# A change to a kernel

A Trainium2 kernel in raw Bass for eight cores. Each change is traced through the code before it is run; then its result is given, and at the end why.

## The inputs

The reference program's inputs, by name, type and shape, before any split over the cores:

~~~text
x: float32 [2, 512, 512]
ctx_2048: float32 [2, 1024, 512]
pos_BxS2: int32 [2, 1024]
itok_BxS_4096_4607: int32 [2, 512]
L0_xattn_Wq: float32 [2048, 512]
L0_xattn_Wk: float32 [512, 512]
L0_xattn_Wv: float32 [512, 512]
L0_xattn_Wo: float32 [512, 2048]
L0_xattn_q_norm_w: float32 [128]
L0_xattn_k_norm_w: float32 [128]
L0_ffn_gate_w: float32 [8, 512]
L0_ffn_w1: float32 [8, 352, 512]
L0_ffn_w2: float32 [8, 512, 352]
L0_ffn_w3: float32 [8, 352, 512]
L0_ffn_sw1: float32 [352, 512]
L0_ffn_sw2: float32 [512, 352]
L0_ffn_sw3: float32 [352, 512]
L0_ffn_expert_bias: float32 [8]
~~~

## The kernel

This version passes the check below. Parts that the changes do not touch are left out, as marked.

~~~python
from contextlib import ExitStack
import numpy as np
from concourse import mybir
F32, F32R, BF16, I32 = mybir.dt.float32, mybir.dt.float32r, mybir.dt.bfloat16, mybir.dt.int32
ACT, ALU, AX = mybir.ActivationFunctionType, mybir.AluOpType, mybir.AxisListType
CORES = 8
P = 128
B, S, D = 2, 512, 512
CTX = 1024
H, KVH, HD = 16, 4, 128
REP = H // KVH
DC = D // P
XB, CB = S // P, CTX // P
KT = XB + CB
KEYS = CTX + S
CHUNK = 512
KC = KEYS // CHUNK
PER_CHUNK = CHUNK // P
SCALE = 1.0 / float(np.sqrt(np.float32(HD)))
RMS_EPS, LN_EPS = 1e-6, 1e-5
HALF = HD // 2
E, TOP_K, F = 8, 2, 352
NF = -(-F // P)
FP = NF * P
W_EXP = 2 * DC * FP + NF * D
OWN = 3
X_TILES = (OWN, KT - 3, KT - 2, KT - 1)
C_TILES = tuple(i for i in range(KT) if i not in X_TILES)
LAST = KT - 1
SLOT = {i: (2 if i in (OWN, LAST) else i % 2 if i < OWN else (i - 1) % 2) for i in range(KT)}
BEFORE = {i: max((j for j in range(i) if SLOT[j] == SLOT[i]), default=None) for i in range(KT)}
PROJ = [
    ("k", 0), ("k", 1), ("v", 0), ("v", 1), ("k", 2), ("k", 3), ("v", 2), ("v", 3), ("q", 0), ("v", 4), ("k", 4),
    ("k", 5), ("v", 5), ("k", 6), ("k", 7), ("v", 6), ("q", 1), ("k", 8), ("v", 7), ("q", 2), ("v", 8), ("k", 9),
    ("q", 3), ("k", 10), ("k", 11), ("v", 9), ("v", 10), ("v", 11),
]
UNIT = {}
for _p in PROJ:
    if _p[0] != "v":
        UNIT[_p] = len(UNIT)
NU = len(UNIT)
FIRST_MAXIMA = [((0, 4), (h, h + 1)) for h in range(REP)] + [((4, 8), (h, h + 1)) for h in range(REP)] + [
    (tiles, heads) for tiles in ((8, 10), (10, KT)) for heads in ((0, 2), (2, 4))]
NMAX = KC * REP
assert len(FIRST_MAXIMA) == NMAX
X_FREE = 8
MAXIMA_IN = (2, 2, 1, 2, 0, 1, 2, 2)
MAXIMA = {kt: tuple(range(sum(MAXIMA_IN[:kt]), sum(MAXIMA_IN[:kt + 1]))) for kt in range(KT)}
STEPS = KVH * KT
RING = 3
ANGLE_PARTS = (slice(0, 2), slice(2, 6), slice(6, KT))
WARM_UP = 9
KEEP_WARM = 11
KEEP_WARM_COPY = 2
SW_PIECES = 2 * DC + NF
SW_AT = {(1, 9): 0, (1, 10): 1, (1, 11): 8, (2, 9): 2, (2, 10): 3, (2, 11): 4,
         (3, 1): 5, (3, 2): 6, (3, 3): 7, (3, 5): 9, (3, 7): 10}
SW_ORDER = [SW_AT[at] for at in sorted(SW_AT)]
SW_AFTER = {n: -(-(n + 1) * FP // (2 * REP * P)) if n < 2 * DC else 0 for n in range(SW_PIECES)}
assert sorted(SW_ORDER) == list(range(SW_PIECES))
assert all(g >= SW_AFTER[n] for (g, kt), n in SW_AT.items())
OUT_AT = 3
VEC_SHIFT = ((6, 7, 11), (5, 7, 11), (5, 7, 11), (3, 5, 7, 9))
VEC_STEPS = tuple(g * KT + kt for g in range(KVH) for kt in VEC_SHIFT[g])
MAX_SPREAD = 10
assert min(VEC_SHIFT[0]) >= 5 and all(min(v) >= 2 for v in VEC_SHIFT)
HALVES = tuple(slice(j * D // 2, (j + 1) * D // 2) for j in range(2))
LAST_OUT = tuple((h, slice(0, D), h) for h in range(REP - 1)) + ((REP - 1, HALVES[0], 6), (REP - 1, HALVES[1], 3))
def two_pi_parts():
    left, parts = 2 * np.pi, []
    for _ in range(3):
        e = np.floor(np.log2(left)) - 7
        part = np.floor(left / 2.0 ** e) * 2.0 ** e
        parts.append(float(part))
        left -= part
    return parts + [float(np.float32(left))]
ANGLE_STEPS = 4 + len(two_pi_parts())
def max_part(g, k):
    if g == 0:
        return FIRST_MAXIMA[k]
    c, h = divmod(k, REP)
    return (c * PER_CHUNK, (c + 1) * PER_CHUNK), (h, h + 1)
def max_bank(j):
    return 1 if j < X_FREE else j % 2
def used_count(s):
    g, kt = divmod(s, KT)
    return (KT - 1) * g + max(kt, 1)
def build(nc, x, ctxt, pos, wk, wv, wq, wo, normw, inv_freq, ident, wexp, sw13, sw2, gate, expert_bias, before, out):
    with ExitStack() as top:
        def sem(name):
            return top.enter_context(nc.semaphore(name))
        def sb(name, shape, dt=F32):
            return top.enter_context(nc.sbuf_tensor(name, shape, dt))
        def overlaid(name, shape):
            with nc.sbuf_tensor(name + "_plain", shape, F32) as plain:
                pass
            with nc.sbuf_tensor(name + "_16", shape[:-1] + [2 * shape[-1]], BF16) as short:
                pass
            return plain, sb(name, shape, F32R), short
        KV_G = 4 * KEYS
        kv_plain, kv, kv_16 = overlaid("kv", [P, KVH, KV_G])
# ... lines 102 to 110 left out
        earlier = sb("earlier", [P, E, E])
# ... lines 112 to 133 left out
        WORK = 22912
        work_plain, work, work_16 = overlaid("work", [P, WORK])
        def part(at, n, dt=F32):
            if dt == BF16:
                return work_16[:, 2 * at:2 * (at + n)]
            return (work if dt == F32R else work_plain)[:, at:at + n]
        W = DC * 512
# ... lines 141 to 149 left out
        A_EXPERT_END = at
# ... lines 151 to 179 left out
        acc = part(at, 2 * 512).rearrange("p (j k) -> p j k", j=2)
# ... lines 181 to 189 left out
        W_OUT = REP * D
# ... lines 191 to 194 left out
        EXPERT_AFTER = [-1, -1] + [(2 * W_OUT + (e + 1) * W_EXP // 2 - 1) // KV_G for e in range(E - 2)]
# ... lines 196 to 224 left out
        banks = top.enter_context(nc.psum_tensor("banks", [P, 8, 512], F32))
        ps_p, ps_t, ps_x = [banks[:, j] for j in (0, 1, 4, 5)], [banks[:, j] for j in (2, 3)], banks[:, 6]
        ps_s, ps_acc, ps_o, ps_gr, ps_m = [banks[:, j] for j in range(RING)], banks[:, 3], banks[:, 4], banks[:, 5], \
# ... lines 228 to 248 left out
        wv_low = [sem(f"wv_low{j}") for j in range(2)]
        wq_low = [sem(f"wq_low{j}") for j in range(2)]
        stat_done, mv_done, vare_done, rstd_done = sem("stat_done"), sem("mv_done"), sem("vare_done"), sem("rstd_done")
        xn_done, x_turned = sem("xn_done"), sem("x_turned")
        unit_mm, v_mm = sem("unit_mm"), sem("v_mm")
        kn_copied, squared, rms_eps, rms_done = sem("kn_copied"), sem("squared"), sem("rms_eps"), sem("rms_done")
        direct_done, rot_done = sem("direct_done"), sem("rot_done")
        unit_turned, k_high, k_low, v_high, v_low = (
            sem("unit_turned"), sem("k_high"), sem("k_low"), sem("v_high"), sem("v_low"))
        max_mm, max_done, max_joined, diagm_done = sem("max_mm"), sem("max_done"), sem("max_joined"), sem("diagm_done")
        s_mm, p_done, ph_done, pl_done, pv_mm = sem("s_mm"), sem("p_done"), sem("ph_done"), sem("pl_done"), sem("pv_mm")
        acc_done, sums_mm, inv_done = sem("acc_done"), sem("sums_mm"), sem("inv_done")
        part_sums = sem("part_sums")
        max_spread, max_copied, lowered = sem("max_spread"), sem("max_copied"), sem("lowered")
        sw_high_done, sw_low_done = sem("sw_high_done"), sem("sw_low_done")
        xt_high_done, xt_low_done = sem("xt_high_done"), sem("xt_low_done")
        hs_turned, hs_high_done, hs_low_done = sem("hs_turned"), sem("hs_high_done"), sem("hs_low_done")
        o_copied, out_mm = sem("o_copied"), sem("out_mm")
        x_added, xt_turned, xt_copied, gated, scored = (
            sem("x_added"), sem("xt_turned"), sem("xt_copied"), sem("gated"), sem("scored"))
        scores_scaled, hs_padded = sem("scores_scaled"), sem("hs_padded")
        picking, weighed, wb_mm = sem("picking"), sem("weighed"), sem("wb_mm")
        weight_split, diag_high_done, diag_low_done = sem("weight_split"), sem("diag_high_done"), sem("diag_low_done")
        diag_low_rest = sem("diag_low_rest")
        xe_done, up_mm, silu_done, h_done, down_mm, y_added = (
            sem("xe_done"), sem("up_mm"), sem("silu_done"), sem("h_done"), sem("down_mm"), sem("y_added"))
        def per_head(ap):
            return ap.rearrange("p (h d) -> p h d", d=HD)
        def tile_of(kind, i):
            if kind == "k":
                cols = slice(i * P, (i + 1) * P)
                return kh[:, :, cols], kl[:, :, cols]
            return per_head(q[:, i, 0]), per_head(q[:, i, 1])
        def diagonal(eng, dst, values, n):
            return eng.tensor_tensor(
                dst, idt[:, :].rearrange("p (h k) -> p h k", h=1).broadcast_to([P, n, P]),
                values.rearrange("p (h k) -> p h k", k=1).broadcast_to([P, n, P]), ALU.mult)
        def sw_piece(n):
            if n < 2 * DC:
                return tuple(w[:, n // DC, n % DC] for w in (sws, sw_high, sw_low))
            n -= 2 * DC
            return sw2s[:, n], sw2_high[n], sw2_low[:, n]
        def sums_of(ps):
            return ps.rearrange("p (h k) -> p h k", k=P)[:, :, 0:1].rearrange("p h a -> p (h a)")
        def bank(kind, i):
            return ps_p[PROJ.index((kind, i)) % len(ps_p)]
        def table(kind, i):
            return tabs[:, 2 if kind == "q" else i % 2]
        def tables_made(kind, i):
            return OWN + 2 if kind == "q" else i + 1 + (i > OWN)
        with nc.Block() as block:
            @block.sync
            def _(sp):
                def load_c(j):
                    if j >= 2:
                        sp.wait_ge(st_low, C_TILES[j - 2] + 1)
                    sp.dma_start(craw[:, j % 2], ctxt[j]).then_inc(c_loaded[j % 2], 16)
                def load_wq(g):
                    if g < 2:
                        for done, pieces in ((w_low, DC),) if g == 0 else ((wv_low[0], DC // 2), (wv_low[1], DC // 2)):
                            sp.wait_ge(done, pieces)
                    else:
                        for done in wq_low:
                            sp.wait_ge(done, DC // 2 * (g - 1))
                    sp.dma_start(wraw[g % 2], wq[g]).then_inc(wq_loaded[g % 2], 16)
# ... lines 314 to 343 left out
                for g in range(2):
                    sp.dma_start(wos[:, g], wo[g]).then_inc(wo_loaded[g], 16)
                sp.wait_ge(unit_turned, NU)
                sp.wait_ge(squared, REP * NU)
                sp.wait_ge(x_turned, XB)
                sp.dma_start(sws[:, :, :, :], sw13).then_inc(sw_loaded, 16)
# ... lines 350 to 353 left out
                for j, cols in enumerate(HALVES):
                    sp.wait_ge(y_added, j + 2)
                    sp.dma_start(out[:, cols], xres[:, cols]).then_inc(stored, 16)
                sp.wait_ge(stored, 16 * len(HALVES))
            @block.tensor
            def _(pe):
                def project(kind, i, first=0, last=DC):
                    n = PROJ.index((kind, i))
                    tile = OWN if kind == "q" else i
# ... lines 363 to 400 left out
                def turn(kind, i):
# ... lines 402 to 404 left out
                    if u >= 2:
                        pe.wait_ge(k_low, u - 1)
                    pe.wait_ge(direct_done, u + 1)
                    pe.wait_ge(rot_done, u + 1)
# ... lines 409 to 415 left out
                def turn_x(m):
                    if m == 0:
                        pe.wait_ge(idt_loaded, 16)
                    pe.wait_ge(xn_done, m + 1)
                    if m:
                        pe.wait_ge(st_low, X_TILES[m - 1] + 1)
                    for c in range(DC):
                        cols = slice(c * P, (c + 1) * P)
                        mm = pe.transpose(ps_x[:, cols], xring[:, m % 2, cols], idt[:, :])
                    mm.then_inc(x_turned, 1)
                def maxima(g, k):
                    j = NMAX * g + k
                    (first, last), heads = max_part(g, k)
                    pe.wait_ge(k_high, max(UNIT["k", last - 1], UNIT["q", g]) + 1)
                    if j == X_FREE:
                        pe.wait_ge(st_low, KT)
                    elif j:
                        pe.wait_ge(max_done, j if j < X_FREE else j - 1)
                    n = (last - first) * P
                    for h in range(*heads):
                        at = (h - heads[0]) * n
                        mm = pe.matmul(ps_m[max_bank(j)][:, at:at + n], q[:, g, 0, h * P:(h + 1) * P],
                                       kh[:, g, first * P:last * P], start=True, stop=True)
                    mm.then_inc(max_mm, 1)
                def scores(s):
                    g, kt = divmod(s, KT)
                    if s == 0:
                        pe.wait_ge(kn_copied, REP * NU)
                        pe.wait_ge(k_low, UNIT["q", 0] + 1)
                    elif s == 1:
                        pe.wait_ge(v_low, KT - 2)
                    elif s == 2:
                        pe.wait_ge(k_low, NU - 1)
                    else:
                        pe.wait_ge(k_low, NU)
                        pe.wait_ge(ph_done, s - RING + 1)
                    keys = slice(kt * P, (kt + 1) * P)
                    pe.matmul(ps_s[s % RING], kh[:, g, keys], q[:, g, 0], start=True, stop=False)
                    pe.matmul(ps_s[s % RING], kl[:, g, keys], q[:, g, 0], start=False, stop=False)
                    mm = pe.matmul(ps_s[s % RING], kh[:, g, keys], q[:, g, 1], start=False, stop=s in VEC_STEPS)
                    if s in VEC_STEPS:
                        mm.then_inc(s_mm, 1)
                def shift(s):
                    g = s // KT
                    if s in VEC_STEPS:
                        return
                    pe.wait_ge(diagm_done, g + 1)
                    pe.matmul(ps_s[s % RING], minus[:, :], diagm[:, g % 2], start=False, stop=True).then_inc(s_mm, 1)
                def spread_maxima(g):
                    pe.wait_ge(diagm_done, g + 1)
                    if g == 0:
                        pe.wait_ge(v_low, KT)
                    elif g == 1:
                        pe.wait_ge(max_copied, 1)
                    else:
                        pe.wait_ge(x_added, REP * (g - 1))
                    pe.matmul(ps_gr, minus[:, :], diagm[:, g % 2], start=True, stop=True).then_inc(max_spread, 1)
                def values(s):
                    g, kt = divmod(s, KT)
                    keys = slice(kt * P, (kt + 1) * P)
                    if kt == 0:
                        if g:
                            pe.wait_ge(o_copied, g)
                        else:
                            pe.wait_ge(v_low, KT - 1)
                    elif s == KT - 1:
                        pe.wait_ge(v_low, KT)
                    pe.wait_ge(ph_done, s + 1)
                    pe.matmul(ps_o, vh[:, g, keys], ph[:, s % RING], start=(kt == 0), stop=False)
                    pe.matmul(ps_o, vl[:, g, keys], ph[:, s % RING], start=False, stop=False)
                    pe.wait_ge(pl_done, s + 1)
                    pe.matmul(ps_o, vh[:, g, keys], pl[:, s % RING], start=False, stop=(kt == KT - 1)).then_inc(pv_mm, 1)
                def sums(g):
                    pe.wait_ge(acc_done, (KT - 1) * (g + 1) - (g == KVH - 1))
                    if g < KVH - 1:
                        pe.wait_ge(max_copied, g + 2)
                    if 0 < g < KVH - 1:
                        pe.wait_ge(x_added, REP * g)
                    for h in range(REP):
                        cols = slice(h * P, (h + 1) * P)
                        mm = pe.matmul(ps_sums[g][:, cols], acc[:, g % 2, cols], ones[:, :], start=True, stop=True)
                    mm.then_inc(sums_mm, 1)
                def last_sums():
                    pe.wait_ge(p_done, STEPS)
                    for h in range(REP):
                        cols = slice(h * P, (h + 1) * P)
                        mm = pe.matmul(ps_m[1][:, cols], p[:, (STEPS - 1) % RING, cols], ones[:, :],
                                       start=True, stop=True)
                    mm.then_inc(sums_mm, 1)
                def project_out(g, h):
                    pe.wait_ge(wo_loaded[g % 2], 16 * (g // 2 + 1))
                    pe.wait_ge(o_copied, g + 1)
                    pe.wait_ge(inv_done, g + 1)
                    if g or h:
                        pe.wait_ge(x_added, REP * g + h)
                    pe.matmul(ps_gr, oraw[:, h * P:(h + 1) * P], wos[:, g % 2, h], start=True, stop=True)\
                        .then_inc(out_mm, 1)
                def project_out_last():
                    g = KVH - 1
                    pe.wait_ge(wo_loaded[g % 2], 16 * (g // 2 + 1))
                    for h, cols, ps in LAST_OUT:
                        pe.wait_ge(o_copied, g + h + 1)
                        if cols == HALVES[-1]:
                            pe.wait_ge(inv_done, KVH)
                        pe.matmul(banks[:, ps, 0:cols.stop - cols.start], oraw[:, h * P:(h + 1) * P],
                                  wos[:, g % 2, h, cols], start=True, stop=True).then_inc(out_mm, 1)
                def idle(ps, count):
                    for _ in range(count):
                        pe.matmul(ps, minus[:, :], minus[:, :].rearrange("p (a k) -> p a k", a=1)
                                  .broadcast_to([P, 4, P]), start=True, stop=True)
# ... lines 526 to 528 left out
                for step, *what in (
# ... lines 530 to 533 left out
                    (turn, "q", 0), (project, "v", 6), (project, "q", 1), (project, "k", 8), (turn, "k", 4),
                    (turn, "k", 5), (maxima, 0, 0), (project, "v", 7), (maxima, 0, 1), (project, "q", 2),
                    (turn, "k", 6), (turn_x, 2), (maxima, 0, 2), (project, "v", 8), (maxima, 0, 3), (turn, "k", 7),
                    (project, "k", 9), (maxima, 0, 4), (turn_x, 3), (turn, "q", 1), (turn, "k", 8),
                    (project, "q", 3), (maxima, 0, 5), (project, "k", 10), (turn, "q", 2), (project, "k", 11),
                    (turn, "k", 9), (maxima, 0, 6), (project, "v", 9), (turn, "q", 3), (maxima, 0, 7),
                    (project, "v", 10), (turn, "k", 10), (maxima, 0, 8), (maxima, 0, 9), (turn, "k", 11),
                    (project, "v", 11, 0, 2), (maxima, 0, 10), (project, "v", 11, 2, 4), (maxima, 0, 11),
                ):
                    step(*what)
                for s in range(RING):
                    scores(s)
                for s in range(RING):
                    shift(s)
                for k in MAXIMA[0]:
                    maxima(1, k)
                for s in range(STEPS):
                    g, kt = divmod(s, KT)
                    if RING <= s + 2 < STEPS:
                        scores(s + 2)
                        shift(s + 2)
                    if g + 1 < KVH and s:
                        for k in MAXIMA[kt]:
                            maxima(g + 1, k)
                    values(s)
                    if s == 1:
                        spread_maxima(0)
                    elif kt == MAX_SPREAD and g + 1 < KVH:
                        spread_maxima(g + 1)
                    if s == STEPS - 3:
                        sums(g)
                    if g:
                        if kt == 1:
                            sums(g - 1)
                        elif OUT_AT <= kt < OUT_AT + REP:
                            project_out(g - 1, kt - OUT_AT)
                last_sums()
                project_out_last()
                idle(ps_o, KEEP_WARM)
                for j in range(len(HALVES)):
                    pe.wait_ge(xn_done, XB + j + 1)
                    for c in range(j * DC // 2, (j + 1) * DC // 2):
# ... lines 576 to 580 left out
                for c in range(DC):
                    pe.wait_ge(xt_copied, c * len(HALVES) // DC + 1)
                    mm = pe.matmul(ps_gate[:, 0:E], xt[:, c], gatew[:, c], start=(c == 0), stop=(c == DC - 1))
                mm.then_inc(gated, 1)
                def up(r, weights, moving):
                    if r >= 2:
                        pe.wait_ge(h_done, r - 1)
                    for k in range(2):
                        ps = (ps_1, ps_3)[k][r % 2]
                        for f in range(NF):
                            cols = slice(f * P, (f + 1) * P)
                            for c in range(DC):
                                mm = pe.matmul(ps[:, cols], weights[:, k, c, cols], moving[:, c],
                                               start=(c == 0), stop=(c == DC - 1))
                    mm.then_inc(up_mm, 1)
                def shared_up(k, chunks):
                    pe.wait_ge(sw_low_done, SW_PIECES)
                    ps = (ps_1, ps_3)[k][0][:, 0:F]
                    for c in chunks:
                        pe.wait_ge(xt_low_done, c * len(HALVES) // DC + 1)
                        pe.matmul(ps, xt_split[:, 0, c], sw_high[:, k, c, 0:F], start=(c == 0), stop=False)
                        pe.matmul(ps, xt_split[:, 0, c], sw_low[:, k, c, 0:F], start=False, stop=False)
                        mm = pe.matmul(ps, xt_split[:, 1, c], sw_high[:, k, c, 0:F], start=False, stop=(c == DC - 1))
                    if (k, c) == (1, DC - 1):
                        mm.then_inc(up_mm, 1)
                def turn_hidden():
                    pe.wait_ge(h_done, 1)
                    pe.wait_ge(hs_padded, 1)
                    for f in range(NF):
                        cols = slice(f * P, (f + 1) * P)
                        mm = pe.transpose(ps_h[:, cols], hs[:, cols], idt[:, :])
                    mm.then_inc(hs_turned, 1)
                def shared_down():
                    pe.wait_ge(hs_low_done, 1)
                    for half, ps in zip(HALVES, ps_last):
                        for f in range(NF):
                            cols = slice(f * P, (f + 1) * P)
                            pe.matmul(ps[:, 0:D // 2], hs_split[:, 0, cols], sw2_high[f][:, half], start=(f == 0), stop=False)
                            pe.matmul(ps[:, 0:D // 2], hs_split[:, 0, cols], sw2_low[:, f, half], start=False, stop=False)
                            pe.matmul(ps[:, 0:D // 2], hs_split[:, 1, cols], sw2_high[f][:, half], start=False, stop=False)
                def down(r, hidden, weights):
                    pe.wait_ge(h_done, r + 1)
                    last = r == E
                    for cols, ps in zip(HALVES, ps_last) if last else ((slice(0, D), ps_y),):
                        for f in range(NF):
                            mm = pe.matmul(ps[:, 0:cols.stop - cols.start], hidden[:, f * P:(f + 1) * P],
                                           weights[:, f, cols], start=(f == 0 and r == 1),
                                           stop=(f == NF - 1 and r >= E - 1))
                        mm.then_inc(down_mm, 1)
                def expert_up(e):
                    pe.wait_ge(expert_loaded[e], 16)
                    pe.wait_ge(xe_done, e + 1)
                    up(1 + e, experts[e][:, 0:2 * DC * FP].rearrange("p (k c f) -> p k c f", k=2, c=DC), xe[:, e % 2])
                def expert_down(e):
                    down(1 + e, hb[:, e % 2],
                         experts[e][:, 2 * DC * FP:W_EXP].rearrange("p (f d) -> p f d", f=NF))
# ... lines 637 to 659 left out
            def _(act):
                def copy(dst, src):
                    return act.activation(dst, src, ACT.Copy)
                def high(i):
                    if i == LAST:
                        act.wait_ge(unit_mm, UNIT["q", KVH - 1] + 1)
# ... lines 666 to 668 left out
                    if i in X_TILES:
                        act.wait_ge(x_turned, X_TILES.index(i) + 1)
                        src = ps_x.rearrange("p (c k) -> p c k", c=DC)
                    else:
# ... lines 673 to 676 left out
                def key_weights_high(c):
                    act.wait_ge(wk_loaded[c], 16)
                    copy(wkv[:, 0, 0, c], wraw[0][:, c]).then_inc(w_high, 1)
                def value_weights_high(c):
                    act.wait_ge(wv_loaded[c], 16)
                    copy(wkv[:, 1, 0, c], wraw[1][:, c]).then_inc(w_high, 1)
                def query_weights_high(g, c):
                    act.wait_ge(wq_loaded[g % 2], 16 * (g // 2 + 1))
                    if g:
                        act.wait_ge(unit_mm, UNIT["q", g - 1] + 1)
                    copy(wqs[:, 0, c], wraw[g % 2][:, c]).then_inc(w_high, 1)
                def sines(k):
                    tiles = ANGLE_PARTS[k]
                    act.wait_ge(ang_step, ANGLE_STEPS * (k + 1))
                    act.activation(turns[:, tiles], ang[:, tiles], ACT.Sin, scale=0.5).then_inc(half_ready, 1)
                    act.activation(sin[:, tiles], ang[:, tiles], ACT.Sin).then_inc(sin_ready, 1)
                def squares(kind, i):
                    u = UNIT[kind, i]
                    act.wait_ge(unit_mm, u + 1)
                    if u >= 2:
                        act.wait_ge(rms_done, u - 1)
                    if u:
                        act.wait_ge(squared, REP * u)
                    for h in range(REP):
                        cols = slice(h * HD, (h + 1) * HD)
                        act.activation(sq[:, cols], bank(kind, i)[:, cols], ACT.Square, scale=float(HD) ** -0.5,
                                       accum_out=ss[:, u % 2, h:h + 1]).then_inc(squared, 1)
                def normed(kind, i):
                    u = UNIT[kind, i]
                    act.wait_ge(rms_done, u + 1)
                    if u >= 2:
                        act.wait_ge(rot_done, u - 1)
                        act.wait_ge(direct_done, u - 1)
                    for h in range(REP):
                        cols = slice(h * HD, (h + 1) * HD)
                        act.activation(kn[:, u % 2, cols], bank(kind, i)[:, cols], ACT.Copy,
                                       scale=rr[:, u % 2, h:h + 1]).then_inc(kn_copied, 1)
                def value_high(i):
                    act.wait_ge(v_mm, i + 1)
                    if i == CB:
                        for done in wq_low:
                            act.wait_ge(done, DC // 2 * (KVH - 1))
                    copy(vh[:, :, i * P:(i + 1) * P], per_head(bank("v", i))).then_inc(v_high, 1)
                def turned_high(kind, i):
                    u = UNIT[kind, i]
                    act.wait_ge(unit_turned, u + 1)
                    if (kind, i) == ("q", 1):
                        act.wait_ge(cos_ready, len(ANGLE_PARTS))
                        act.wait_ge(sin_ready, len(ANGLE_PARTS))
                    if (kind, i) == ("q", KVH - 1):
                        act.wait_ge(st_low, C_TILES[-1] + 1)
                    copy(tile_of(kind, i)[0], per_head(ps_t[u % 2])).then_inc(k_high, 1)
# ... lines 729 to 757 left out
                act.wait_ge(made, 3)
                act.activation(warm[:, :], ones[:, 0:1], ACT.Exp)
                for s in range(STEPS):
                    g, kt = divmod(s, KT)
                    if s in VEC_STEPS:
                        act.wait_ge(lowered, VEC_STEPS.index(s) + 1)
                    else:
                        act.wait_ge(s_mm, s + 1)
                    if s >= RING:
                        act.wait_ge(pl_done, s - RING + 1)
                        act.wait_ge(acc_done, used_count(s - RING))
                    act.activation(p[:, s % RING], ps_s[s % RING], ACT.Exp, scale=SCALE).then_inc(p_done, 1)
                    if s >= RING:
                        act.wait_ge(pv_mm, s - RING + 1)
                    act.activation(ph[:, s % RING], ps_s[s % RING], ACT.Exp, scale=SCALE).then_inc(ph_done, 1)
                    if (g, kt) in SW_AT:
                        n = SW_AT[g, kt]
                        if SW_AFTER[n]:
                            act.wait_ge(s_mm, KT * SW_AFTER[n])
                        act.wait_ge(sw_loaded, 32)
                        copy(sw_piece(n)[1], sw_piece(n)[0]).then_inc(sw_high_done, 1)
                    if s == 2 or (kt == KT - 1 and g + 1 < KVH):
                        spread = 0 if s == 2 else g + 1
                        act.wait_ge(max_spread, spread + 1)
                        if spread == 1:
                            act.wait_ge(s_mm, KT)
                        copy(lowered_by[spread], ps_gr).then_inc(max_copied, 1)
                    if (g and kt == 0) or s == STEPS - 1:
                        done = g if kt == 0 else KVH
                        act.wait_ge(pv_mm, KT * done)
# ... lines 788 to 800 left out
                act.wait_ge(rstd_done, XB + 1)
                act.activation(score[:, :], ps_gate[:, 0:E], ACT.Sigmoid, scale=rstd[:, XB:XB + 1]).then_inc(scored, 1)
                act.activation(warm[:, :], ones[:, 0:1], ACT.Silu)
                act.wait_ge(weight_split, 2)
                for e in range(E // 2):
                    act.activation(diag_low[:, e], idt[:, :], ACT.Copy, scale=weight_low[:, e:e + 1]).then_inc(diag_low_done, 1)
                for r in range(1 + E):
                    act.wait_ge(up_mm, r + 1)
# ... lines 809 to 819 left out
            def _(pool):
                def rsqrt(m):
                    pool.wait_ge(mv_done, m + 1)
                    pool.tensor_scalar(vare[:, m:m + 1], mv[:, m, 1:2], LN_EPS, None, ALU.add).then_inc(vare_done, 1)
                    pool.wait_ge(vare_done, m + 1)
                    pool.tensor_tensor(rstd[:, m:m + 1], vare[:, m:m + 1], mhalf[:, 0:1], ALU.pow).then_inc(rstd_done, 1)
                def tables(i, j, k):
                    for a, src in ((0, cos), (1, sin)):
                        last = pool.tensor_tensor(
                            tabs[:, j, a].rearrange("p (a d) -> p a d", a=2),
                            src[:, i:i + 1, :].broadcast_to([P, 2, HALF]),
                            nw[:, k, a].rearrange("p (a d) -> p a d", a=2), ALU.mult)
                    last.then_inc(tabs_done, 1)
                def key_tables(i):
                    if i >= 2:
                        pool.wait_ge(rot_done, UNIT["k", i - 2] + 1)
                        pool.wait_ge(direct_done, UNIT["k", i - 2] + 1)
                    for k, tiles in enumerate(ANGLE_PARTS):
                        if i == tiles.start:
                            pool.wait_ge(sin_ready, k + 1)
                            pool.wait_ge(cos_ready, k + 1)
                    tables(i, i % 2, 0)
                def query_tables():
                    tables(OWN, 2, 1)
                def rms(kind, i):
                    u = UNIT[kind, i]
                    pool.wait_ge(squared, REP * (u + 1))
                    if u >= 2:
                        pool.wait_ge(kn_copied, REP * (u - 1))
                    pool.tensor_scalar(sse[:, u % 2], ss[:, u % 2], RMS_EPS, None, ALU.add).then_inc(rms_eps, 1)
                    pool.wait_ge(rms_eps, u + 1)
                    pool.tensor_tensor(rr[:, u % 2], sse[:, u % 2], mhalf[:, :], ALU.pow).then_inc(rms_done, 1)
                def direct(kind, i):
                    u = UNIT[kind, i]
                    pool.wait_ge(kn_copied, REP * (u + 1))
                    if u >= 2:
                        pool.wait_ge(unit_turned, u - 1)
                    pool.wait_ge(tabs_done, tables_made(kind, i))
                    pool.tensor_tensor(per_head(kc[:, u % 2]), per_head(kn[:, u % 2]),
                                       table(kind, i)[:, 0:1, :].broadcast_to([P, REP, HD]), ALU.mult)\
                        .then_inc(direct_done, 1)
                def value_weights_low(c):
                    pool.wait_ge(w_high, DC + c + 1)
                    pool.tensor_tensor(wkv[:, 1, 1, c], wraw[1][:, c], wkv[:, 1, 0, c].bitcast(F32), ALU.subtract)\
                        .then_inc(wv_low[1], 1)
                def query_weights_low(g, c):
                    pool.wait_ge(w_high, DC * (2 + g) + c + 1)
                    pool.tensor_tensor(wqs[:, 1, c], wraw[g % 2][:, c], wqs[:, 0, c].bitcast(F32), ALU.subtract)\
                        .then_inc(wq_low[1], 1)
                def load_expert(e):
                    pool.dma_start(experts[e], wexp[e]).then_inc(expert_loaded[e], 16)
# ... lines 871 to 894 left out
                pool.wait_ge(v_mm, KT)
                pool.wait_ge(rot_done, NU)
                pool.wait_ge(direct_done, NU)
                pool.wait_ge(squared, REP * NU)
                for e in range(E):
                    if EXPERT_AFTER[e] < 0:
                        load_expert(e)
                for s in range(STEPS):
                    g, kt = divmod(s, KT)
                    pool.wait_ge(ph_done, s + 1)
                    if s >= RING:
                        pool.wait_ge(pv_mm, s - RING + 1)
                    pool.tensor_tensor(pl[:, s % RING], p[:, s % RING], ph[:, s % RING].bitcast(F32), ALU.subtract)\
                        .then_inc(pl_done, 1)
                    if g and kt == 1:
                        pool.wait_ge(pv_mm, KT * g)
                        for e in range(E):
                            if EXPERT_AFTER[e] == g - 1:
                                load_expert(e)
                rsqrt(XB)
                pool.wait_ge(scored, 1)
                pool.wait_ge(rstd_done, XB + 1)
                pool.tensor_scalar(scaled[:, :], score[:, :], rstd[:, XB:XB + 1], None, ALU.mult).then_inc(scores_scaled, 1)
                pool.wait_ge(pv_mm, STEPS)
                pool.memset(hs[:, F:FP], 0.0).then_inc(hs_padded, 1)
                pool.wait_ge(weight_split, 2)
                diagonal(pool, diag_low[:, E // 2:E], weight_low[:, E // 2:E], E // 2).then_inc(diag_low_rest, 1)
            @block.vector
            def _(dve):
                def angles(k, first, last):
                    tiles = ANGLE_PARTS[k]
                    shape = [P, tiles.stop - tiles.start, HALF]
# ... lines 927 to 950 left out
                def cosines(k):
                    tiles = ANGLE_PARTS[k]
                    dve.wait_ge(half_ready, k + 1)
                    dve.tensor_tensor(cos[:, tiles], turns[:, tiles], turns[:, tiles], ALU.mult).then_inc(sin_squared, 1)
                    dve.wait_ge(sin_squared, k + 1)
                    dve.tensor_scalar(cos[:, tiles], cos[:, tiles], -2.0, 1.0, ALU.mult, ALU.add).then_inc(cos_ready, 1)
                def low(i):
                    dve.wait_ge(st_high, i + 1)
                    if i in X_TILES:
                        src = ps_x.rearrange("p (c k) -> p c k", c=DC)
                    else:
                        src = craw[:, C_TILES.index(i) % 2]
                    dve.tensor_tensor(st[:, SLOT[i], 1], src, st[:, SLOT[i], 0].bitcast(F32), ALU.subtract)\
                        .then_inc(st_low, 1)
                def key_weights_low(c):
                    dve.wait_ge(w_high, c + 1)
                    dve.tensor_tensor(wkv[:, 0, 1, c], wraw[0][:, c], wkv[:, 0, 0, c].bitcast(F32), ALU.subtract)\
                        .then_inc(w_low, 1)
                def value_weights_low(c):
                    dve.wait_ge(w_high, DC + c + 1)
                    dve.tensor_tensor(wkv[:, 1, 1, c], wraw[1][:, c], wkv[:, 1, 0, c].bitcast(F32), ALU.subtract)\
                        .then_inc(wv_low[0], 1)
                def query_weights_low(g, c):
                    dve.wait_ge(w_high, DC * (2 + g) + c + 1)
                    dve.tensor_tensor(wqs[:, 1, c], wraw[g % 2][:, c], wqs[:, 0, c].bitcast(F32), ALU.subtract)\
                        .then_inc(wq_low[0], 1)
                def statistics(m):
                    src = xring[:, m % 2] if m else xres[:, :]
                    dve.wait_ge(x_loaded[m], 16)
                    dve.bn_stats(stats[:, m, :], src).then_inc(stat_done, 1)
                    dve.wait_ge(stat_done, m + 1)
                    dve.bn_aggr(mv[:, m, :], stats[:, m, :]).then_inc(mv_done, 1)
                def normalise_x(m):
                    src = xring[:, m % 2] if m else xres[:, :]
                    dst = xring[:, m % 2]
                    dve.wait_ge(rstd_done, m + 1)
                    dve.wait_ge(mv_done, m + 1)
                    dve.tensor_scalar(dst, src, mv[:, m, 0:1], rstd[:, m:m + 1], ALU.subtract, ALU.mult)\
                        .then_inc(xn_done, 1)
                def rotate(kind, i):
                    u = UNIT[kind, i]
                    dve.wait_ge(kn_copied, REP * (u + 1))
                    dve.wait_ge(tabs_done, tables_made(kind, i))
                    if u >= 2:
                        dve.wait_ge(unit_turned, u - 1)
                    halves = per_head(kn[:, u % 2]).rearrange("p h (a d) -> p h a d", a=2)
                    dve.tensor_tensor(per_head(ks[:, u % 2]).rearrange("p h (a d) -> p h a d", a=2), halves[:, :, ::-1, :],
                                      table(kind, i)[:, 1:2].rearrange("p h (a d) -> p h a d", a=2)
                                      .broadcast_to([P, REP, 2, HALF]), ALU.mult).then_inc(rot_done, 1)
                def value_low(i):
                    dve.wait_ge(v_high, i + 1)
                    if i == CB:
                        for done in wq_low:
                            dve.wait_ge(done, DC // 2 * KVH)
                    cols = slice(i * P, (i + 1) * P)
                    dve.tensor_tensor(vl[:, :, cols], per_head(bank("v", i)), vh[:, :, cols].bitcast(F32), ALU.subtract)\
                        .then_inc(v_low, 1)
                def turned_low(kind, i):
                    u = UNIT[kind, i]
                    dve.wait_ge(k_high, u + 1)
                    upper, lower = tile_of(kind, i)
                    dve.tensor_tensor(lower, per_head(ps_t[u % 2]), upper.bitcast(F32), ALU.subtract).then_inc(k_low, 1)
                def maxima(g, k):
                    j = NMAX * g + k
                    (first, last), heads = max_part(g, k)
                    c = (first + 2) // PER_CHUNK if g == 0 and first == 10 else first // PER_CHUNK
                    n, count = (last - first) * P, heads[1] - heads[0]
                    dve.wait_ge(max_mm, j + 1)
                    dve.tensor_reduce(mx[:, g % 2, heads[0]:heads[1], c:c + 1].rearrange("p h a -> p (h a)"),
                                      ps_m[max_bank(j)][:, 0:count * n].rearrange("p (h k) -> p h k", h=count),
                                      AX.X, ALU.max).then_inc(max_done, 1)
                def shifts(g):
                    dve.wait_ge(max_done, NMAX * (g + 1))
                    dve.tensor_reduce(mtop[:, g % 2], mx[:, g % 2, :, 0:KC + (g == 0)], AX.X, ALU.max)\
                        .then_inc(max_joined, 1)
                    dve.wait_ge(max_joined, g + 1)
                    if g >= 2:
                        dve.wait_ge(s_mm, KT * (g - 1))
                    else:
                        dve.wait_ge(unit_mm, NU)
                    diagonal(dve, diagm[:, g % 2].rearrange("p (h k) -> p h k", h=REP), mtop[:, g % 2], REP)\
                        .then_inc(diagm_done, 1)
                for step, *what in (
# ... lines 1034 to 1053 left out
                    (turned_low, "k", 7), (query_weights_low, 3, 2), (maxima, 0, 4),
                    (rotate, "q", 2), (value_low, 8), (turned_low, "q", 1), (turned_low, "k", 8), (maxima, 0, 5),
                    (rotate, "k", 9), (low, 11), (rotate, "q", 3),
                    (turned_low, "q", 2), (maxima, 0, 6), (rotate, "k", 10), (turned_low, "k", 9),
                    (value_low, 9), (maxima, 0, 7), (rotate, "k", 11), (turned_low, "q", 3),
                    (value_low, 10), (maxima, 0, 8), (turned_low, "k", 10), (maxima, 0, 9),
                    (maxima, 0, 10), (maxima, 0, 11), (shifts, 0), (turned_low, "k", 11), (value_low, 11),
                ):
                    step(*what)
                def add_head(g, h):
                    dve.wait_ge(out_mm, REP * g + h + 1)
                    dve.wait_ge(inv_done, g + 1)
                    if g or h:
                        dve.wait_ge(x_added, REP * g + h)
                    dve.scalar_tensor_tensor(out=xres[:, :], in0=ps_gr, scalar=inv[:, g % 2, h:h + 1], in1=xres[:, :],
                                             op0=ALU.mult, op1=ALU.add).then_inc(x_added, 1)
                for s in range(STEPS):
                    g, kt = divmod(s, KT)
                    if 1 <= kt and s < STEPS - 1:
                        dve.wait_ge(p_done, s + 1)
                        if s == 1:
                            dve.wait_ge(k_low, NU)
                        else:
                            dve.wait_ge(acc_done, (KT - 1) * g + kt - 1)
                        last = kt == KT - 1 or s == STEPS - 2
                        if last and g >= 2:
                            dve.wait_ge(sums_mm, g - 1)
                        dve.tensor_tensor(acc[:, g % 2] if last else ps_acc, p[:, (s - 1) % RING] if kt == 1 else ps_acc,
                                          p[:, s % RING], ALU.add).then_inc(acc_done, 1)
                    if g and OUT_AT < kt <= OUT_AT + REP:
                        add_head(g - 1, kt - OUT_AT - 1)
                    if s + 2 in VEC_STEPS:
                        dve.wait_ge(s_mm, s + 3)
                        dve.wait_ge(max_copied, (s + 2) // KT + 1)
                        dve.tensor_tensor(ps_s[(s + 2) % RING], ps_s[(s + 2) % RING], lowered_by[(s + 2) // KT], ALU.add)\
                            .then_inc(lowered, 1)
                    if g + 1 < KVH:
                        for k in MAXIMA[kt]:
                            maxima(g + 1, k)
                        if kt == 8:
                            shifts(g + 1)
                    if (g, kt) in SW_AT:
                        n = SW_AT[g, kt]
                        plain, high, low = sw_piece(n)
                        dve.wait_ge(sw_high_done, SW_ORDER.index(n) + 1)
                        dve.tensor_tensor(low, plain, high.bitcast(F32), ALU.subtract).then_inc(sw_low_done, 1)
                    if s == STEPS - 1:
                        dve.wait_ge(sums_mm, KVH)
                        dve.tensor_copy(inv[:, g % 2], sums_of(ps_sums[g])).then_inc(part_sums, 1)
                        dve.wait_ge(part_sums, 1)
                        dve.wait_ge(sums_mm, KVH + 1)
                        dve.tensor_tensor(inv[:, g % 2], inv[:, g % 2], sums_of(ps_m[1]), ALU.add).then_inc(part_sums, 1)
                        dve.wait_ge(part_sums, 2)
                        dve.reciprocal(inv[:, g % 2], inv[:, g % 2]).then_inc(inv_done, 1)
                    if g and kt == 2:
                        dve.wait_ge(sums_mm, g)
                        dve.reciprocal(inv[:, (g - 1) % 2], sums_of(ps_gr)).then_inc(inv_done, 1)
                dve.wait_ge(inv_done, KVH)
# ... lines 1112 to 1117 left out
                for j, cols in enumerate(HALVES):
                    dve.wait_ge(x_added, REP * KVH + j)
                    dve.bn_stats(stats[:, XB + j, :], xres[:, cols]).then_inc(stat_done, 1)
                dve.wait_ge(stat_done, XB + len(HALVES))
                dve.bn_aggr(mv[:, XB, :], stats[:, XB:XB + len(HALVES), :].rearrange("p a k -> p (a k)"))\
                    .then_inc(mv_done, 1)
                for cols in HALVES:
                    dve.wait_ge(mv_done, XB + 1)
                    dve.tensor_scalar(xc[:, cols], xres[:, cols], mv[:, XB, 0:1], None, ALU.subtract).then_inc(xn_done, 1)
                for j in range(len(HALVES)):
                    chunks = slice(j * DC // 2, (j + 1) * DC // 2)
                    dve.wait_ge(xt_high_done, j + 1)
                    dve.tensor_tensor(xt_split[:, 1, chunks], xt[:, chunks], xt_split[:, 0, chunks].bitcast(F32),
                                      ALU.subtract).then_inc(xt_low_done, 1)
                def rows(ap):
                    return ap.rearrange("p (a e) -> p a e", a=1).broadcast_to([P, E, E])
                def cols(ap):
                    return ap.rearrange("p (e a) -> p e a", a=1).broadcast_to([P, E, E])
# ... lines 1136 to 1159 left out
                def expert_input(e):
                    dve.wait_ge(wb_mm, e // 4 + 1)
                    if e >= 2:
                        dve.wait_ge(up_mm, e)
                    dve.tensor_tensor(xe[:, e % 2], xt, ps_wb[e // 4][:, (e % 4) * P:(e % 4 + 1) * P]
                                      .rearrange("p (a k) -> p a k", a=1).broadcast_to([P, DC, P]), ALU.mult)\
                        .then_inc(xe_done, 1)
                def hidden(r, dst):
                    dve.wait_ge(silu_done, r + 1)
                    if r >= 3:
                        dve.wait_ge(down_mm, r - 2)
                    dve.tensor_tensor(dst, sil[:, r % 2], ps_3[r % 2][:, 0:FP], ALU.mult).then_inc(h_done, 1)
# ... lines 1172 to 1191 left out
def kernel(**inputs):
# ... lines 1193 to 1195 left out
    def across(row):
        return np.broadcast_to(row, (P,) + row.shape)
    def chunked(w):
        return w.reshape(-1, DC, P).transpose(2, 1, 0)
    def up_weight(w):
        rows = np.zeros(w.shape[:-2] + (FP, D), w.dtype)
        rows[..., :F, :] = w
        return np.moveaxis(rows.reshape(w.shape[:-2] + (FP, DC, P)), (-1, -2, -3), (-3, -2, -1))
    def down_weight(w):
        rows = np.zeros(w.shape[:-2] + (FP, D), w.dtype)
        rows[..., :F, :] = np.swapaxes(w, -1, -2)
        return np.swapaxes(rows.reshape(w.shape[:-2] + (NF, P, D)), -2, -3)
# ... lines 1208 to 1225 left out
    for core in range(CORES):
# ... lines 1227 to 1240 left out
    args = [nc.dram_tensor(f"in_{n}", maps[0][n].shape, mybir.dt.from_np(maps[0][n].dtype), kind="ExternalInput").ap()
            for n in names]
    args.append(nc.dram_tensor("out_0", (P, D), F32, kind="ExternalOutput").ap())
# ... lines 1244 to 1248 left out
~~~

## The check

Each version is built for the chip and then run in the instruction-level simulator with its race detector on. The run must end, and the outputs must be finite and agree with the reference within bounds. A version can fail by a data race, a semaphore race, a deadlock, NaN or inf, wrong values, a read of memory that it has not written, or a refusal by the build. The simulator fills memory that was never written with NaN and refuses most reads of bytes that still belong to an earlier tile. The race detector takes semaphore waits and drains, with what follows from them, as order. Queue order serves between TensorE's matmuls and transposes, except in the row-tile case below; on another engine it does not order a compute instruction's write after an earlier compute instruction's read, whatever the distance. It also counts as data races, when nothing orders them, two engines on one PSUM bank and 32-partition quadrant, reads included; two matmuls from different row tiles of one tiling mode into one bank and quadrant; and two Pool instructions in which different Q7 cores both read or both write the same 16 partitions, the cores being counted from each operand's start partition. A wait on an engine's compute instruction covers its earlier compute instructions. Most reads of SBUF or PSUM bytes last written under another tensor's name are refused, padding included.

## Change 1, to the kernel above

~~~diff
--- before.py
+++ after.py
@@ -44,9 +44,12 @@
 NMAX = KC * REP
 assert len(FIRST_MAXIMA) == NMAX
 X_FREE = 8
-MAXIMA_IN = (2, 2, 1, 2, 0, 1, 2, 2)
-MAXIMA = {kt: tuple(range(sum(MAXIMA_IN[:kt]), sum(MAXIMA_IN[:kt + 1]))) for kt in range(KT)}
 STEPS = KVH * KT
+MAXIMA_IN = (2, 2, 1, 2, 0, 1, 2, 2, 0, 0, 0, 0) * (KVH - 1)
+SHIFT_AT = (8, 20, 32)
+LATER_MAXIMA = [(g, k) for g in range(1, KVH) for k in range(NMAX)]
+MAXIMA = {s: LATER_MAXIMA[sum(MAXIMA_IN[:s]):sum(MAXIMA_IN[:s + 1])] for s in range(len(MAXIMA_IN))}
+assert sum(MAXIMA_IN) == len(LATER_MAXIMA)
 RING = 3
 ANGLE_PARTS = (slice(0, 2), slice(2, 6), slice(6, KT))
 WARM_UP = 9
@@ -84,7 +87,7 @@
     return 1 if j < X_FREE else j % 2
 def used_count(s):
     g, kt = divmod(s, KT)
-    return (KT - 1) * g + max(kt, 1)
+    return (KT - 1) * g + kt
 def build(nc, x, ctxt, pos, wk, wv, wq, wo, normw, inv_freq, ident, wexp, sw13, sw2, gate, expert_bias, before, out):
     with ExitStack() as top:
         def sem(name):
@@ -258,7 +261,7 @@
         max_mm, max_done, max_joined, diagm_done = sem("max_mm"), sem("max_done"), sem("max_joined"), sem("diagm_done")
         s_mm, p_done, ph_done, pl_done, pv_mm = sem("s_mm"), sem("p_done"), sem("ph_done"), sem("pl_done"), sem("pv_mm")
         acc_done, sums_mm, inv_done = sem("acc_done"), sem("sums_mm"), sem("inv_done")
-        part_sums = sem("part_sums")
+        part_sums, acc_begun = sem("part_sums"), sem("acc_begun")
         max_spread, max_copied, lowered = sem("max_spread"), sem("max_copied"), sem("lowered")
         sw_high_done, sw_low_done = sem("sw_high_done"), sem("sw_low_done")
         xt_high_done, xt_low_done = sem("xt_high_done"), sem("xt_low_done")
@@ -449,6 +452,8 @@
                     else:
                         pe.wait_ge(k_low, NU)
                         pe.wait_ge(ph_done, s - RING + 1)
+                        if (s - RING) % KT == 0:
+                            pe.wait_ge(acc_begun, (s - RING) // KT + 1)
                     keys = slice(kt * P, (kt + 1) * P)
                     pe.matmul(ps_s[s % RING], kh[:, g, keys], q[:, g, 0], start=True, stop=False)
                     pe.matmul(ps_s[s % RING], kl[:, g, keys], q[:, g, 0], start=False, stop=False)
@@ -545,16 +550,15 @@
                     scores(s)
                 for s in range(RING):
                     shift(s)
-                for k in MAXIMA[0]:
-                    maxima(1, k)
+                for of in MAXIMA[0]:
+                    maxima(*of)
                 for s in range(STEPS):
                     g, kt = divmod(s, KT)
                     if RING <= s + 2 < STEPS:
                         scores(s + 2)
                         shift(s + 2)
-                    if g + 1 < KVH and s:
-                        for k in MAXIMA[kt]:
-                            maxima(g + 1, k)
+                    for of in MAXIMA.get(s, ()) if s else ():
+                        maxima(*of)
                     values(s)
                     if s == 1:
                         spread_maxima(0)
@@ -770,6 +774,11 @@
                     if s >= RING:
                         act.wait_ge(pv_mm, s - RING + 1)
                     act.activation(ph[:, s % RING], ps_s[s % RING], ACT.Exp, scale=SCALE).then_inc(ph_done, 1)
+                    if kt == 0:
+                        act.wait_ge(acc_done, (KT - 1) * g)
+                        if g == 0:
+                            act.wait_ge(k_low, NU)
+                        act.activation(ps_acc, ps_s[s % RING], ACT.Exp, scale=SCALE).then_inc(acc_begun, 1)
                     if (g, kt) in SW_AT:
                         n = SW_AT[g, kt]
                         if SW_AFTER[n]:
@@ -906,6 +915,11 @@
                         pool.wait_ge(pv_mm, s - RING + 1)
                     pool.tensor_tensor(pl[:, s % RING], p[:, s % RING], ph[:, s % RING].bitcast(F32), ALU.subtract)\
                         .then_inc(pl_done, 1)
+                    if (g, kt) in SW_AT:
+                        n = SW_AT[g, kt]
+                        plain, high, low = sw_piece(n)
+                        pool.wait_ge(sw_high_done, SW_ORDER.index(n) + 1)
+                        pool.tensor_tensor(low, plain, high.bitcast(F32), ALU.subtract).then_inc(sw_low_done, 1)
                     if g and kt == 1:
                         pool.wait_ge(pv_mm, KT * g)
                         for e in range(E):
@@ -1071,14 +1085,14 @@
                     g, kt = divmod(s, KT)
                     if 1 <= kt and s < STEPS - 1:
                         dve.wait_ge(p_done, s + 1)
-                        if s == 1:
-                            dve.wait_ge(k_low, NU)
+                        if kt == 1:
+                            dve.wait_ge(acc_begun, g + 1)
                         else:
                             dve.wait_ge(acc_done, (KT - 1) * g + kt - 1)
                         last = kt == KT - 1 or s == STEPS - 2
                         if last and g >= 2:
                             dve.wait_ge(sums_mm, g - 1)
-                        dve.tensor_tensor(acc[:, g % 2] if last else ps_acc, p[:, (s - 1) % RING] if kt == 1 else ps_acc,
+                        dve.tensor_tensor(acc[:, g % 2] if last else ps_acc, ps_acc,
                                           p[:, s % RING], ALU.add).then_inc(acc_done, 1)
                     if g and OUT_AT < kt <= OUT_AT + REP:
                         add_head(g - 1, kt - OUT_AT - 1)
@@ -1087,16 +1101,10 @@
                         dve.wait_ge(max_copied, (s + 2) // KT + 1)
                         dve.tensor_tensor(ps_s[(s + 2) % RING], ps_s[(s + 2) % RING], lowered_by[(s + 2) // KT], ALU.add)\
                             .then_inc(lowered, 1)
-                    if g + 1 < KVH:
-                        for k in MAXIMA[kt]:
-                            maxima(g + 1, k)
-                        if kt == 8:
-                            shifts(g + 1)
-                    if (g, kt) in SW_AT:
-                        n = SW_AT[g, kt]
-                        plain, high, low = sw_piece(n)
-                        dve.wait_ge(sw_high_done, SW_ORDER.index(n) + 1)
-                        dve.tensor_tensor(low, plain, high.bitcast(F32), ALU.subtract).then_inc(sw_low_done, 1)
+                    for of in MAXIMA.get(s, ()):
+                        maxima(*of)
+                    if s in SHIFT_AT:
+                        shifts(SHIFT_AT.index(s) + 1)
                     if s == STEPS - 1:
                         dve.wait_ge(sums_mm, KVH)
                         dve.tensor_copy(inv[:, g % 2], sums_of(ps_sums[g])).then_inc(part_sums, 1)
~~~

### Trace

1. The diff, hunk by hunk.
   - Constants: `MAXIMA_IN` now spans 36 steps, `MAXIMA` holds (g, k) pairs keyed by s, and `SHIFT_AT` is new.
   - `used_count`: `max(kt, 1)` becomes `kt`.
   - New semaphore `acc_begun`.
   - `scores`: one more wait when `(s - RING) % KT == 0`, guarding `ps_s` banks 0 to 2.
   - PE loop: calls `maxima(*of)`.
   - ACT loop: at kt = 0, a third Exp from `ps_s` into `ps_acc` (bank 3).
   - Pool loop: takes over the `sw_piece` subtraction and the increments of `sw_low_done`.
   - DVE loop: the kt = 1 add reads `ps_acc` instead of the earlier `p` slot and waits on `acc_begun`; maxima and shifts are indexed by s; the SW subtraction is gone.

2. Maxima schedule. KT = 12, NMAX = 3*4 = 12, and one period of `MAXIMA_IN` sums to 12, so three periods sum to 36 = len(`LATER_MAXIMA`) and the assert holds. s = 0 gives (1,0),(1,1). s = 12 starts at sum 12, giving (2,0),(2,1). s = 31 (kt 7) gives (3,10),(3,11). s = 36 and above yields `()`. On PE, s = 0 is skipped in the loop and issued before it, as the former `and s` did. `SHIFT_AT` 8, 20, 32 gives shifts 1, 2, 3 at kt 8. PE and DVE use the same order, so `max_mm` and `max_done` count as before.

3. `used_count`. DVE increments `acc_done` once for each kt from 1 to 11, and in the last group only to kt 10: 33 + 10 = 43, which matches `sums(3)` waiting for 44 - 1. The `p` slot of a kt = 0 step now has only Pool's `pl` as reader. At s = 15 ACT overwrites the slot of step 12: it waits `pl_done` 13 and `acc_done` 11, enough because no DVE add reads step 12. At s = 16 the occupant is step 13, read by add number 12, and `used_count(13)` = 12. At s = 47 the occupant is 44: 33 + 8 = 41, the add of kt 8. At s = 3 the wait is for 0, which is met at once and needs no protection.

4. Does the new ACT write to bank 3 meet an old user? Bank 3 is `ps_t[1]`, used in the prologue. At g = 0 ACT waits `k_low` for NU = 16. The last unit is ("k", 11), u = 15, in bank 3, and its `turned_low` is DVE's last. That DVE step waited `k_high`, so ACT's own reads and PE's transposes are behind it too. The bytes are in `banks` under one name, written by this Exp before any add reads them. An fp32 write to PSUM from ScalarE is allowed by the Trainium skill's PSUM page, so the operand is legal.

5. Later groups. At s = 12 ACT waits `acc_done` 11: the add of s = 11, which reads `ps_acc` for the last time and writes `acc[:, 0]`. At s = 24 the count is 22, at s = 36 it is 33. Then `acc_begun` reaches g + 1, and DVE's add at kt = 1 waits for that value. The old `k_low` and `acc_done` waits dropped at kt = 1 are implied through ACT's. Both directions on bank 3 are ordered, and kt = 2 onward still waits for the preceding `acc_done`. The final `project_out_last` use of bank 3 comes after `sums(3)` waited for 43.

6. Can PE overwrite the score bank while the third Exp reads it? Step 0 uses bank 0, next written by `scores(3)`, which reaches the `else` branch: `ph_done` 1 and `acc_begun` (3-3)//12+1 = 1. For s = 15 it is 2, for s = 27 it is 3, for s = 39 it is 4. Other occupants have two Exps and `ph_done` covers both. DVE's `lowered` add into that bank is for step s or s + 3 behind `s_mm`; kt = 0 is never in `VEC_SHIFT`. No same-bank overlap remains.

7. Is there a cycle through `acc_begun`? ACT at s = 12 waits for DVE's add of s = 11, which needs `p_done` 12 (already issued by ACT at s = 11) and `acc_done` 10. DVE before it: at s = 9 the lowering of step 11 needs `s_mm` 12 and `max_copied` 1; PE issues `scores(11)` in trip 9, needing `ph_done` 9. At s = 11 ACT also waits `max_spread` 2, sent by PE in trip 10 once `diagm_done` is 2 from DVE's s = 8. None needs ACT's step 12. PE's `values(12)` waits `o_copied` 1, which ACT sends after `acc_begun`; DVE's add does not need it. For s = 36 the add of 35 also needs `sums_mm` 1, sent in trip 13. At s = 0, `k_low` NU comes from DVE's prologue, which needs only prologue work. The chain ends.

8. Pool's subtraction. Operands are SBUF, fp32 views with the output as in `pl`, starting at the same partitions, so each Q7 core stays on its own 16; PSUM is not touched. Pool waits `sw_high_done`, whose ACT copy waited `sw_loaded` 32 and, for pieces 0 to 7, `s_mm` of `12*SW_AFTER`. Sample: (1,9), n = 0, waits 12 at step 21; (2,9), n = 2, waits 24 at step 33; (3,1), n = 5, waits 36 at step 37. ACT's copy of step s depends on no later Pool instruction, and `pl_done` for s is issued before Pool waits. Thus no cycle.

9. Could `sw_low` land on memory that DVE used, previously ordered by DVE itself? The placement lines are left out. At the earliest piece, s = 21, Pool is after ACT's wait for `acc_done` `used_count(18)` = 17, so all of DVE's prologue precedes, and PE's through `ph_done`.

10. In the other direction, the last piece is at s = 43. Pool's `pl` of s = 44 follows, and its `pl_done` 45 is awaited by `values(44)`. A wait on this compute instruction covers Pool's earlier compute instructions, so `pv_mm` 48 and the tail writes come after that subtraction. `shared_up` waits `sw_low_done` 11, all from one engine.

11. Waits lost on DVE: `sw_high_done` only. Buffers DVE overwrites later: `mx` and `mtop` are ordered by `max_joined` and by `max_copied`, which stands on `diagm_done`; `diagm` by `s_mm`; `acc` by `sums_mm`; `inv` by `x_added` waits in `add_head`. None relied on the removed one.

12. Values: the third Exp has the same input and scale as `p` of kt = 0, so the sums are equal. The riskiest new access is the Exp into bank 3 at s = 12, 24, 36, closed by `act.wait_ge(acc_done, (KT - 1) * g)` and on the reader side by `dve.wait_ge(acc_begun, g + 1)`. The unseen placement of `sw_low` is the remaining uncertainty. The forecast is a pass.

Verdict before the run: it passes the check (chance of passing: 86 in 100).

### Result

The version passed the check.

## Why change 1 passed

A near version failed with a data race:

~~~text
PsumBankConflict: PSUM bank conflict (core 0): PE WRITE(banks) and the earlier Activation READ(banks) both use PSUM bank 0, partitions 0-31, and nothing orders them: the earlier instruction is Activation instruction #203 and engine PE is only synchronized with Activation instructions through #202.
Prior Instruction I-2334 : ACT Activation wait:S[k_low]>=16 out=[dt.float32@banks_set+1536:[[4096, 128], [1, 512]]] in=[dt.float32@banks_set:[[4096, 128], [1, 512]], 0, 0.0883883491610206, 0] func=ActivationFunctionType.Exp  update:S[acc_begun]++1
[cut]
~~~

From that version to this one:

~~~diff
--- before.py
+++ after.py
@@ -453,4 +453,6 @@
                         pe.wait_ge(k_low, NU)
                         pe.wait_ge(ph_done, s - RING + 1)
+                        if (s - RING) % KT == 0:
+                            pe.wait_ge(acc_begun, (s - RING) // KT + 1)
                     keys = slice(kt * P, (kt + 1) * P)
                     pe.matmul(ps_s[s % RING], kh[:, g, keys], q[:, g, 0], start=True, stop=False)
~~~

The likeliest break is the third Exp, `act.activation(ps_acc, ps_s[s % RING], ACT.Exp, scale=SCALE)`. It reads the score bank after the Exp that increments `ph_done`, so `pe.wait_ge(ph_done, s - RING + 1)` no longer covers the bank's last reader. Steps 0, 12, 24 and 36 all use bank 0, which PE rewrites in `scores(3)`, `scores(15)`, `scores(27)` and `scores(39)`. There the added wait asks for `acc_begun` 1, 2, 3 and 4.

The near version lacks exactly this wait. Its message names the pair: an Activation Exp from bank 0 to `banks_set+1536`, which is bank 3, updating `acc_begun`, against a PE write of bank 0. PE was synchronised through #202, and the reader is #203. The deciding rule, from the check and the PSUM page, is that two engines on one bank and quadrant need an order; the page gives hardware error and wrong reads otherwise. The near version on a chip: not run.

Bank 3 is kept right in both directions: `act.wait_ge(acc_done, (KT - 1) * g)`, with `k_low` at 16 for g = 0, precedes the Exp, and `dve.wait_ge(acc_begun, g + 1)` precedes the first add.

The trace in hindsight. Step 6 decided it: it asked whether PE overwrites the bank under the third Exp and closed this with `acc_begun` 1 to 4, the very wait missing from the near version.

Step 1 is false where it says that the added wait in `scores` guards `ps_s` banks 0 to 2: it runs only at s = 3, 15, 27 and 39, which all use bank 0.

Step 11 is false: "Waits lost on DVE: `sw_high_done` only." The diff also drops DVE's `k_low` wait at s = 1 and its `acc_done` wait at kt = 1 of later groups, as step 5 itself records; `acc_begun` carries both.

Steps 9 and 10 rested on the left-out placement of the `sw_low` pieces, and step 7's sender of `o_copied` is in left-out lines. In the simulator the pass settles the doubt about that placement.

To carry over. When an engine gains another read of a PSUM bank after the instruction whose semaphore frees that bank, check that the next writer waits on the new last reader as well.
